# A change to a kernel

A Trainium2 kernel in raw Bass. Each change is traced through the code before it is run; then its result is given, and at the end why.

## The inputs

The reference program's inputs, by name, type and shape:

~~~text
L0_attn_a_x: float32 [4, 1024, 256]
L0_attn_a_w_qkv: float32 [256, 768]
L0_attn_a_b_qkv: float32 [768]
L0_attn_a_w_out: float32 [256, 256]
L0_attn_a_b_out: float32 [256]
L0_attn_b_log_dt: float32 [256]
L0_attn_b_A_real_log: float32 [256, 64]
L0_attn_b_A_imag: float32 [256, 64]
L0_attn_b_C_real: float32 [256, 64]
L0_attn_b_C_imag: float32 [256, 64]
L0_attn_b_D: float32 [256]
L0_attn_b_W_out: float32 [256, 512]
L0_attn_b_b_out: float32 [512]
L0_ffn_w_gate: float32 [704, 256]
L0_ffn_w_up: float32 [704, 256]
L0_ffn_w_down: float32 [256, 704]
~~~

## The kernel

This version passes the check below. Parts that the changes do not touch are left out, as marked.

~~~python
from contextlib import ExitStack
import numpy as np
import concourse.bass as bass
from concourse import mybir
F32 = mybir.dt.float32
BF16 = mybir.dt.bfloat16
I32 = mybir.dt.int32
ALU = mybir.AluOpType
ACT = mybir.ActivationFunctionType
AX = mybir.AxisListType
P = 128
BATCH, SEQ, D = 4, 1024, 256
DT = D // P
TPB = SEQ // P
NT = BATCH * TPB
HEADS, HD = 16, 16
HALF_WINDOW = 32
QW = 32
KW = QW + 2 * HALF_WINDOW
WPT = P // QW
QT = 64
KT = QT + 2 * HALF_WINDOW
TPT = P // QT
VC = HD + 1
FIRST_REGION = 48128
FF = 704
FFT = -(-FF // P)
# ... lines 28 to 38 left out
VALS, PARTS, TURNS = 4, 2, 3
MODES = 64
CH = 64
CPT = P // CH
SUB = CH // 2
NCHUNK = SEQ // CH
LA, LB = 32, 32
HC = 16
GN = HC * LB
GCH = D // HC
ROW = SEQ + P
TW = SEQ + CH
G, RING = 2, 6
CPB = 8
EPS = 1e-5
NEG = -1e30
# ... lines 55 to 58 left out
TWO_PI = 6.283184
ONES = float(np.array([0x3F803F80], np.uint32).view(np.float32)[0])
B_QKV, B_OUT, B_S4 = 0, 3 * D, 4 * D
LEAD = 7
# ... lines 63 to 80 left out
def hybrid_block_kernel(nc, a, out):
    pe, act, dve, pool, sp = nc.tensor, nc.scalar, nc.vector, nc.gpsimd, nc.sync
    with ExitStack() as ctx:
# ... lines 84 to 88 left out
        banks = ctx.enter_context(nc.psum_tensor("banks", [P, 8, 512], F32))
        x = sb("x", [P, NT, D], F32)
        wgu = sb("w_gate_up", [P, 2, DT, 2, FF], BF16)
        wdn = sb("w_down", [P, 2, FFT, D], BF16)
        wqkv = sb("w_qkv", [P, 2, DT, 3 * D], BF16)
        wout = sb("w_out", [P, 2, DT, D], BF16)
        ws4 = sb("w_s4", [P, 2, DT, 2 * D], BF16)
        bias3 = sb("bias3", [3, 3 * D + D + 2 * D], BF16)
        ones3 = sb("ones3", [3, P], BF16)
        ident = sb("ident", [P, P], F32)
        flip = sb("flip", [P, P], F32)
        identb = sb("identb", [P, P], BF16)
        wmask = sb("wmask", [P, 3, KW], BF16)
        zeros = sb("zeros", [P, HEADS * VC], F32)
        mhalf = sb("mhalf", [P, 1], F32)
        stats = sb("stats", [P, 6, 6], F32)
        mv = sb("mv", [P, 6, 2], F32)
        rstd = sb("rstd", [P, 6, 1], F32)
# ... lines 107 to 114 left out
        b_rows = dram("b_rows", [3, 6 * D], BF16)
        xin = a["x"].rearrange("b (t p) d -> p (b t) d", p=P)
        xout = out.rearrange("b (t p) d -> p (b t) d", p=P)
        with ExitStack() as own:
# ... lines 119 to 137 left out
            g_a, g_k, g_cos, g_sin, g_mag, g_P, g_Q = (sb(f"s4b_{k}", [P, GN], F32, own)
# ... lines 139 to 159 left out
        with ExitStack() as own:
            at_xn = [sb(f"at_xn{i}", [P, D], F32, own) for i in range(2)]
# ... lines 162 to 164 left out
            K = sb("k_stack", [P, 2, HEADS // 2, SEQ + 2 * HALF_WINDOW], BF16, own)
            vt = [sb(f"v_tok{i}", [P, HEADS, VC], F32, own) for i in range(2)]
# ... lines 167 to 171 left out
            kmask = sb("kmask", [KT, 3, P], BF16, own)
# ... lines 173 to 175 left out
        with ExitStack() as own:
            X = sb("s4_x", [P, D, CPT, TPB * BATCH, 2], BF16, own)
            T = [sb(f"s4_t{i}", [P, G, ROW], BF16, own) for i in range(RING)]
# ... lines 179 to 181 left out
        B_ST, B_AV, B_O, B_X, B_QK, B_G = 2, 3, 4, 5, 6, 7
        B_GATE, B_UP, B_GU, B_Z, B_Y, B_D, B_MAG = 0, 1, 2, 3, 4, 5, 6
# ... lines 184 to 192 left out
        def matmul3(o, lhs, rhs, start, stop):
            pe.matmul(o, lhs[0], rhs[0], start=start, stop=False)
            pe.matmul(o, lhs[0], rhs[1], start=False, stop=False)
            return pe.matmul(o, lhs[1], rhs[0], start=False, stop=stop)
# ... lines 197 to 204 left out
        WJOBS = [(r, min(P, FF - r * P)) for r in range(FFT)] + [(r, P) for r in range(DT)]
# ... lines 206 to 213 left out
        def wq_parts(w, half):
            r, rows = WJOBS[w]
# ... lines 216 to 219 left out
        def wq_copies(w, half, v):
            r, rows = WJOBS[w]
            bank = banks[:, B_G, :].rearrange("p (q t) -> p q t", t=P)
            if w < FFT:
                return [(wgu[:, v, :, :, r * P:r * P + rows],
                         bank.rearrange("p (c g) t -> p c g t", c=DT)[:, :, :, 0:rows])]
            if half == 0:
                return [(wdn[:, v, 0:4, r * P:(r + 1) * P], bank)]
            return [(wdn[:, v, 4, r * P:(r + 1) * P], bank[:, 0, :]),
                    (wdn[0:FF % P, v, 5, r * P:(r + 1) * P], bank[0:FF % P, 1, :])]
# ... lines 230 to 248 stand in the diff
                    sp.dma_start(v_rows[b, e:e + HALF_WINDOW, :], zeros[0:HALF_WINDOW, :]).then_inc(s["v_edge"], 16)
            zb = zeros[:].bitcast(BF16)
# ... lines 251 to 263 stand in the diff
                    sp.dma_start(par[:, j, :, dup, :], a[name].rearrange("(t p) n -> p t n", p=P)
                                 ).then_inc(s["par_in"], 16)
            for i, src in ((3, a["w_out"]), (4, a["w_s4"][:, 0:D]), (5, a["w_s4"][:, D:2 * D])):
                sp.wait_ge(s["w_low"], i - 2)
                sp.dma_start(plain[i - 3][:], src.rearrange("(t p) n -> p t n", p=P)).then_inc(s[f"plain_in{i - 3}"], 16)
# ... lines 269 to 271 left out
        def sp_slot(k, u, slot):
            p = k + LEAD - 1
            if u == 0 and 0 <= p < NT:
                bb, t = divmod(p, TPB)
                r0 = HALF_WINDOW + t * P
                sp.wait_ge(s["v_copied"], p + 1)
                sp.dma_start(v_rows[bb, r0:r0 + P, :], vt[p % 2][:].rearrange("p h c -> p (h c)")
                             ).then_inc(s[f"v_row{p % 2}"], 16)
# ... lines 280 to 290 left out
            p = k + LEAD - 2
            if u == 0 and 0 <= p < NT and p % 4 == 3:
                half = p // 4
                sp.wait_ge(s["qk_out"], 128 * (half + 1))
# ... lines 295 to 302 stand in the diff
                        for r, v in enumerate(((0, 1, 0), (0, 0, 1))[w]):
                            src = qk_rows[h, w, v].rearrange("(s e) d t -> e d s t", e=2)[even]
                            p0, c0 = 64 * even + 16 * r, h * (SEQ // 2) + w * HALF_WINDOW
                            dst = Q[p0:p0 + 16] if w == 0 else K[p0:p0 + 16, (half // 2) % 2]
                            sp.dma_start(dst[:, :, c0:c0 + SEQ // 2], src).then_inc(s[f"stacked{h}"], 16)
            n = k - 1
            if u == 2 and 0 <= n < NT:
# ... lines 310 to 313 left out
                for even in range(2):
                    for v in range(2):
                        r0 = HEADS * v + (HEADS // 2) * even
                        sp.dma_start(Q[64 * even + 48 + v:64 * even + 49 + v, :, t * P:(t + 1) * P],
                                     nmaxT[r0:r0 + HEADS // 2, n % 2, :]).then_inc(s[f"max_in{n % 2}"], 16)
            n = k - 1
            if u == 3 and 0 <= n < NT:
# ... lines 321 to 323 left out
                for m in range(max(n - 1, b * TPB), min(n + 2, (b + 1) * TPB)):
                    sp.wait_ge(s[f"v_row{m % 2}"], 16 * (m // 2 + 1))
                if n == 0:
                    sp.wait_ge(s["v_edge"], 16 * 8)
                src = v_rows[b]
                src = bass.AP(tensor=src.tensor, offset=src.offset + t * P * HEADS * VC,
                              ap=[[HEADS * VC, KT], [QT * HEADS * VC, TPT], [1, HEADS * VC]])
                sp.dma_start(vw[n % 2][:], src).then_inc(s[f"v_win{n % 2}"], 16)
            w, j = wq_at(slot + 5)
            if j == 0:
                r, rows = WJOBS[w]
# ... lines 335 to 343 left out
            if j == 7:
                sp.wait_ge(s["kern_low"], c + 1)
                for v in range(2):
                    dst = kern_rev[v, c * HC:(c + 1) * HC, 0:SEQ].rearrange("h (a b) -> a h b", b=LB)
                    sp.dma_start(dst, kh[c % 2][:, v, :].rearrange("p (h b) -> p h b", b=LB)
                                 ).then_inc(s[f"kern_out{c % 2}"], 16)
        def wq_loaded(w):
            return 32 * (w + 1) if w < FFT else 32 * FFT + 16 * (w + 1 - FFT)
        def pool_program():
            step = Count()
# ... lines 354 to 404 stand in the diff
                        pool_f1_rstd((k - 5) // TPB, settle)
                if k == OVER:
# ... lines 407 to 410 left out
                if k >= OVER:
                    pool_feed(0, k - OVER - AHEAD - 1, step)
            for k in range(NT + DOWN + 2):
                if k == 0:
                    pool_f1_rstd(NT // TPB - 1, settle)
                pool_feed(0, k, step)
            pool.wait_ge(s["conv"], D // G)
# ... lines 418 to 423 stand in the diff
        def pool_feed(f, k, step):
            c = f * WSTEPS + k + AHEAD
# ... lines 426 to 450 left out
        def pool_rstd(n, slot, aggr, done, step):
            pool.wait_ge(s[aggr], n % NT + 1)
            if done == "f_rstd" and n >= NT + 2:
                pool.wait_ge(s["f_norm"], n - 1)
            if done == "sp_rstd" and n >= 2:
                pool.wait_ge(s["sp_norm"], n - 1)
            pool.tensor_scalar(rstd[:, slot, :], mv[:, slot, 1:2], EPS, None, ALU.add).then_inc(s["pool_step"], 1)
            pool.wait_ge(s["pool_step"], step.up())
            if done == "at_rstd":
                pool.tensor_tensor(rstd[:, slot, :], rstd[:, slot, :], mhalf[:], ALU.pow).then_inc(s[done], 1)
                return
            pool.tensor_tensor(rstd[:, slot, :], rstd[:, slot, :], mhalf[:], ALU.pow).then_inc(s["pool_step"], 1)
            pool.wait_ge(s["pool_step"], step.up())
            pool.tensor_scalar(nbias[:, slot, :], mv[:, slot, 0:1], rstd[:, slot, :], -1.0, ALU.mult, ALU.mult
                               ).then_inc(s[done], 1)
        def pool_wq(slot):
            w, j = wq_at(slot)
            if j == WQ_ROUND:
                r, rows = WJOBS[w]
# ... lines 470 to 559 left out
        def act_lay(n):
# ... lines 561 to 564 left out
            words = X[:].rearrange("p d j n v -> p (d j n v)").bitcast(F32)
            words = words.rearrange("p (d j n) -> p j d n", d=D, j=CPT)
            src = spread[n % 2][:].rearrange("p j d v -> p (j d v)").bitcast(F32)
            act.activation(words[:, :, :, i * BATCH + b], src.rearrange("p (j d) -> p j d", j=CPT), ACT.Copy
                           ).then_inc(s["x_laid"], 1)
        def act_y_high(n):
# ... lines 571 to 573 left out
            act.activation(yT[n % 2][:, 0], by_tile(banks[:, B_Y, 0:D]), ACT.Copy).then_inc(s["y_high"], 1)
# ... lines 575 to 579 left out
        def act_slot(k, u, slot):
            U = 4 * k + u
            p = k + LEAD
            if slot in W_SLOTS:
                i = W_SLOTS.index(slot)
                dst, c = WPIECES[i]
                act.wait_ge(s[f"plain_in{i % 3}"], 16 * (i // 3 + 1))
                act.activation(dst[:, 0, :, c:c + D], plain[i % 3][:], ACT.Copy).then_inc(s["w_high"], 1)
            if u == 3 and 0 <= k - 3 < NT:
# ... lines 589 to 591 left out
                    act.wait_ge(s["out_proj"], n - 1)
                act.activation(oT[n % 2][:, 0], by_tile(banks[:, B_O, 0:D]), ACT.Copy).then_inc(s["o_high"], 1)
# ... lines 594 to 610 stand in the diff
                    act.wait_ge(s["v_proj"], p - 1)
                act.activation(at_xT[p % 2][:, 0], by_tile(banks[:, B_X, 0:D]), ACT.Copy).then_inc(s["x_high"], 1)
            act_wq(slot)
            act_gen(slot)
            V = U - LAG
            if 0 <= V < UNITS:
# ... lines 617 to 619 left out
                act.activation(pT[V % PT][:], banks[:, B_ST, :].rearrange("p (h t) -> p h t", h=4), ACT.Exp,
                               scale=float(HD) ** -0.5).then_inc(s["exp"], 1)
        def act_wq(slot):
            w, j = wq_at(slot)
            if j == WQ_ABS:
                r, rows = WJOBS[w]
# ... lines 626 to 629 left out
                act.activation(wq_mag[0:rows, 0:n], wq_val[0:rows, 0:n], ACT.Abs, scale=TWO22).then_inc(s["wq_abs"], 1)
            half = wq_half(w, j, WQ_HIGH)
# ... lines 632 to 638 stand in the diff
        def act_gen(slot):
            c, j = gen_at(slot)
            if slot == GEN_SINES:
                act.wait_ge(s["gen_turns"], 1)
                act.activation(er[:], er[:], ACT.Sin, bias=ph[:, 1:2], scale=-TWO_PI)
                act.activation(ei[:], ei[:], ACT.Sin, scale=-TWO_PI).then_inc(s["gen_sines"], 1)
            if j == 3:
# ... lines 646 to 651 left out
                act.activation(g_sin[:], g_sin[:], ACT.Sin, scale=-TWO_PI).then_inc(s["gen_sines"], 1)
            if j == 7:
# ... lines 654 to 656 left out
                act.activation(kh[c % 2][:, 0, :], banks[0:LA, B_G, :], ACT.Copy).then_inc(s["kern_high"], 1)
# ... lines 658 to 699 left out
        def act_double(g):
            if g < D // G and g % 8 == 7:
                act.wait_ge(s[f"ring{g % RING}"], 32 * (g // RING + 1))
                t = T[g % RING]
                act.activation(t[CH:P, :, 0:TW], t[0:CH, :, SUB:SUB + TW], ACT.Copy).then_inc(s["doubled_act"], 1)
        def act_gelu(b):
            dst = y[:, :, b * CPB:(b + 1) * CPB].rearrange("p n c -> p c n")
            act.wait_ge(s["summed"], b + 1)
            act.activation(dst, dst, ACT.Gelu_apprx_tanh).then_inc(s["gelu"], 1)
# ... lines 709 to 723 stand in the diff
            for k in range(NT + DOWN + 2):
                dve_feed1(k)
# ... lines 726 to 778 left out
        def dve_stats(n, slot, done, ready):
            if ready:
                dve.wait_ge(s[ready[0]], ready[1])
            dve.bn_stats(stats[:, slot, :], x[:, n % NT, :]).then_inc(s["dve_step"], 1)
            dve.wait_ge(s["dve_step"], dve_step.up())
            if done == "f_aggr" and n >= NT + 2:
                dve.wait_ge(s["f_rstd"], n - NT - 1)
            if done == "sp_aggr" and n >= 2:
                dve.wait_ge(s["sp_rstd"], n - 1)
            dve.bn_aggr(mv[:, slot, :], stats[:, slot, :]).then_inc(s[done], 1)
# ... lines 789 to 796 stand in the diff
                dve.wait_ge(s["w_high"], i + 1)
                dve.tensor_tensor(dst[:, 1, :, c:c + D], plain[i % 3][:], dst[:, 0, :, c:c + D], ALU.subtract
                                  ).then_inc(s["w_low"], 1)
            if u == 1 and 0 <= k - 3 < NT:
# ... lines 801 to 803 left out
                dve.reciprocal(rs[:, n % 2, :].unsqueeze(2), o[:, :, HD:VC]).then_inc(s["dve_step"], 1)
# ... lines 805 to 813 left out
            if 0 <= U < UNITS:
                scores = banks[:, U % 2, 0:4 * KW].rearrange("p (h k) -> p h k", h=4)
                dve.wait_ge(s["scores"], U + 1)
                dve.tensor_reduce(mx[:, k % 2, 4 * u:4 * u + 4], scores, AX.X, ALU.max).then_inc(s["maxed"], 1)
            if u == 0 and 0 <= k - 1 < NT:
# ... lines 819 to 825 left out
                dve.scalar_tensor_tensor(out=low, in0=mx[:, n % 2, :], scalar=-1.0, in1=high, op0=ALU.mult,
                                         op1=ALU.subtract).then_inc(s["neg_max"], 1)
            if u == 1 and 0 <= k - 1 < NT:
# ... lines 829 to 832 left out
                dve.tensor_copy(nmaxT[:, n % 2, :], banks[0:2 * HEADS, 1, 4 * KW:512]).then_inc(s["max_moved"], 1)
            if u == 0 and 0 <= p - 1 < NT:
                pos = ((p - 1) % 4) * P
# ... lines 836 to 860 stand in the diff
                dve.bn_stats(f1_stats[:], x[:, n, :]).then_inc(s["dve_step"], 1)
                dve.wait_ge(s["dve_step"], dve_step.up())
                dve.bn_aggr(f1_mv[:, n, :], f1_stats[:]).then_inc(s["f1_aggr"], 1)
# ... lines 864 to 869 stand in the diff
                dve.tensor_copy(bpart[:, k, :], bcol[:]).then_inc(s["dve_step"], 1)
                dve.wait_ge(s["dve_step"], dve_step.up())
                if k < 2:
                    dve.tensor_tensor(bcol[:], bcol[:], bpart[:, k, :], ALU.subtract).then_inc(s["dve_step"], 1)
                    dve.wait_ge(s["dve_step"], dve_step.up())
            dve.memset(rs[:, 0, :], 0.0).then_inc(s["b_split"], 1)
        def dve_wq(slot):
# ... lines 877 to 879 left out
            r, rows = WJOBS[w]
# ... lines 881 to 907 left out
            if half is not None:
                dve.wait_ge(s["wq_high"], wq_rounds(w) + half + 1)
                for (dst, src), (high, _) in zip(wq_copies(w, half, 1), wq_copies(w, half, 0)):
                    ins = dve.tensor_tensor(dst, src, high, ALU.subtract)
                ins.then_inc(s["wq_low"], 1)
        def dve_gen(slot):
# ... lines 914 to 931 left out
            if j == 4:
                dve.wait_ge(s["gen_sines"], c + 2)
                dve.tensor_tensor(v3(g_cos), v3(g_cos), by_h(al), ALU.mult)
                dve.tensor_tensor(v3(g_sin), v3(g_sin), by_h(be), ALU.mult).then_inc(s["gen_parts"], 1)
            if j == 5:
                dve.wait_ge(s["gen_parts"], c + 1)
                dve.tensor_tensor(g_P[:], g_cos[:], g_sin[:], ALU.add).then_inc(s["gen_sum"], 1)
            if j == 6:
                dve.tensor_tensor(g_Q[:], g_Q[:], g_mag[:], ALU.mult).then_inc(s["gen_q"], 1)
                dve.wait_ge(s["gen_sum"], c + 1)
                dve.tensor_tensor(g_P[:], g_P[:], g_k[:], ALU.mult).then_inc(s["gen_prod"], 1)
        def dve_kern_low(slot):
            c, j = gen_at(slot - 1)
            if j == 7:
                dve.wait_ge(s["kern_high"], c + 1)
                dve.tensor_tensor(kh[c % 2][:, 1, :], banks[0:LA, B_G, :], kh[c % 2][:, 0, :], ALU.subtract
                                  ).then_inc(s["kern_low"], 1)
        def dve_gen_setup():
            def settle(ins):
# ... lines 951 to 957 stand in the diff
                yield settle(dve.tensor_scalar(k, k, MAGIC, None, ALU.subtract))
                yield settle(dve.scalar_tensor_tensor(out=r, in0=k, scalar=-0.693359375, in1=r, op0=ALU.mult, op1=ALU.add))
# ... lines 960 to 962 left out
                for c in (720.0, 120.0, 24.0, 6.0, 2.0, 1.0):
                    yield settle(dve.scalar_tensor_tensor(out=q, in0=q, scalar=1 / c, in1=r, op0=ALU.add, op1=ALU.mult))
# ... lines 965 to 972 stand in the diff
            for i in range(3):
                yield settle(dve.tensor_copy(parts[i], dvec[:]))
                if i < 2:
                    yield tt(dvec[:], dvec[:], parts[i], ALU.subtract)
            yield settle(dve.tensor_scalar(acc, parts[0], ident[0:3, 0:1], None, ALU.mult))
            yield settle(dve.scalar_tensor_tensor(out=acc, in0=parts[1], scalar=ident[0:3, 1:2], in1=acc, op0=ALU.mult,
                                                  op1=ALU.add))
            yield dve.scalar_tensor_tensor(out=dsel[:], in0=parts[2], scalar=ident[0:3, 2:3], in1=acc, op0=ALU.mult,
                                           op1=ALU.add).then_inc(s["d_split"], 1)
# ... lines 982 to 997 stand in the diff
            yield settle(dve.scalar_tensor_tensor(out=dre[:], in0=dt, scalar=-1.0, in1=mar, op0=ALU.mult, op1=ALU.mult))
            yield tt(th[:], dt, pn[:, 1, :], ALU.mult)
            yield settle(dve.tensor_scalar(t1, th[:], float(1 / (2 * np.pi)), MAGIC, ALU.mult, ALU.add))
            yield settle(dve.tensor_scalar(t1, t1, MAGIC, None, ALU.subtract))
# ... lines 1002 to 1007 left out
            yield settle(dve.scalar_tensor_tensor(out=f32[:], in0=f[:], scalar=float(LB), in1=t1, op0=ALU.mult,
                                                  op1=ALU.subtract))
            yield settle(dve.tensor_scalar(dre32[:], dre[:], float(LB), None, ALU.mult))
            for dst, phase in ((er[:], ph[:, 0:1]), (ei[:], 0.0)):
                yield settle(dve.tensor_scalar(dst, f[:], phase, MAGIC, ALU.add, ALU.add))
# ... lines 1013 to 1018 stand in the diff
            yield tt(ei[:], ei[:], re, ALU.mult)
            yield settle(dve.tensor_scalar(er[:], er[:], 1.0, None, ALU.subtract))
            Ai, Cr, Ci = pn[:, 1, :], pn[:, 2, :], pn[:, 3, :]
# ... lines 1022 to 1097 left out
        def dve_sum(b):
            src = banks[:, b % 4, :].rearrange("p (c n v) -> p c n v", c=CPB, v=2)
# ... lines 1100 to 1102 left out
        def pe_program():
# ... lines 1104 to 1114 left out
            for k in range(-AHEAD - 3, NT + DOWN):
# ... lines 1116 to 1118 left out
                if 0 <= n < NT:
# ... lines 1120 to 1126 left out
                    for cc in range(DT):
                        ins = matmul3(o, (yT[n % 2][:, 0, cc], yT[n % 2][:, 1, cc]), (ws4[:, 0, cc], ws4[:, 1, cc]),
# ... lines 1129 to 1131 left out
                if 0 <= n < NT:
# ... lines 1133 to 1138 left out
                    for cc in range(DT):
                        ins = pe.transpose(banks[:, B_Y, cc * P:(cc + 1) * P], y[:, n % TPB * BATCH + n // TPB, cc * P:(cc + 1) * P],
# ... lines 1141 to 1146 left out
        def pe_slot(k, u, slot):
            U = 4 * k + u
            p = k + LEAD
            if slot in PAR_SLOTS:
# ... lines 1151 to 1156 left out
                for j in range(2):
                    for t in range(DT):
                        ins = pe.transpose(banks[:, B_G, j * D + t * P:j * D + (t + 1) * P],
# ... lines 1160 to 1172 left out
            if u == 1 and 0 <= k - 4 < NT:
# ... lines 1174 to 1176 left out
                for c in range(DT):
                    ins = matmul3(banks[:, B_O, D:2 * D], (oT[n % 2][:, 0, c], oT[n % 2][:, 1, c]),
                                  (wout[:, 0, c], wout[:, 1, c]), False, c == DT - 1)
                ins.then_inc(s["out_proj"], 1)
            if u == 2 and p < NT:
# ... lines 1182 to 1184 left out
                for c in range(DT):
                    ins = pe.transpose(banks[:, B_X, c * P:(c + 1) * P], at_xn[p % 2][:, c * P:(c + 1) * P], ident[:])
                ins.then_inc(s["x_turned"], 1)
# ... lines 1188 to 1193 left out
            if u == 2 and 0 <= k - 3 < NT:
# ... lines 1195 to 1199 left out
                for c in range(DT):
                    ins = pe.transpose(banks[:, B_O, c * P:(c + 1) * P], flat[:, c * P:(c + 1) * P], ident[:])
                ins.then_inc(s["o_turned"], 1)
# ... lines 1203 to 1211 left out
        def pe_dense():
            pe.wait_ge(s["qk_low"], NT)
            for _ in range(DENSE):
                pe.matmul(banks[:, B_QK, :].rearrange("p (h t) -> p h t", h=4), identb[:],
                          kmask[:, 1, :].unsqueeze(1).to_broadcast([KT, 4, P]), start=True, stop=True, skip_group_check=True)
        def pe_scores(U):
# ... lines 1218 to 1223 stand in the diff
                    pe.wait_ge(s["stacked1"], 192 * (n // 8 + 1))
            if U >= 2:
                pe.wait_ge(s["maxed"], U - 1)
# ... lines 1227 to 1233 left out
            for hh in range(4):
                h2, p0 = 4 * kk + hh, 64 * even
                for g in range(WPT):
                    q0 = t * P + g * QW
                    ins = pe.matmul(banks[g * QW:(g + 1) * QW, U % 2, hh * KW:(hh + 1) * KW],
                                    Q[p0:p0 + 48, h2, q0:q0 + QW], K[p0:p0 + 48, b % 2, h2, q0:q0 + KW],
                                    start=False, stop=True, skip_group_check=True)
            ins.then_inc(s["scores"], 1)
        def pe_scores_T(V):
# ... lines 1243 to 1245 left out
            if q == 0:
                pe.wait_ge(s[f"max_in{n % 2}"], 64 * (n // 2 + 1))
                if n == 0:
                    pe.wait_ge(s["kmask"], 1)
# ... lines 1250 to 1254 left out
            for hh in range(4):
                h2, p0 = 4 * kk + hh, 64 * even
                for g in range(TPT):
                    q0 = t * P + g * QT
                    ins = pe.matmul(banks[:, B_ST, hh * P + g * QT:hh * P + (g + 1) * QT],
                                    K[p0:p0 + 50, b % 2, h2, q0:q0 + KT], Q[p0:p0 + 50, h2, q0:q0 + QT],
                                    start=False, stop=True, skip_group_check=True)
            ins.then_inc(s["scoresT"], 1)
        def pe_av(U):
            n, q = divmod(U, 4)
            even, kk = divmod(q, 2)
            pe.wait_ge(s["exp"], U + 1)
# ... lines 1267 to 1270 left out
            for hh in range(4):
                h = 2 * (4 * kk + hh) + even
                for g in range(TPT):
                    ins = pe.matmul(banks[g * QT:(g + 1) * QT, B_AV, h * VC:(h + 1) * VC],
                                    pT[U % PT][:, hh, g * QT:(g + 1) * QT], vw[n % 2][:, g, h * VC:(h + 1) * VC],
                                    start=(q == 0 and hh == 0), stop=True, skip_group_check=True)
            ins.then_inc(s["av"], 1)
        def pe_project(p):
            xT = at_xT[p % 2]
            pe.wait_ge(s["x_low"], p + 1)
            if p == 0:
                pe.wait_ge(s["w_low"], 3)
                pe.wait_ge(s["b_back"], 16)
            else:
                pe.wait_ge(s["qk_low"], p)
            for w in range(2 * DT):
                pe.matmul(banks[:, B_QK, w * P:(w + 1) * P], bias3[:, B_QKV + w * P:B_QKV + (w + 1) * P], ones3[:],
# ... lines 1288 to 1303 stand in the diff
            if half is not None:
                r, rows = WJOBS[w]
# ... lines 1306 to 1311 left out
                for place, c0, n in wq_parts(w, half):
                    ins = pe.transpose(banks[0:n, B_G, place * P:place * P + rows], wq_mag[0:rows, c0:c0 + n],
                                       ident[0:rows, 0:rows])
                ins.then_inc(s["wq_turned"], 1)
        def pe_gen(slot):
            c, j = gen_at(slot)
            if j == 7:
# ... lines 1319 to 1327 left out
                for hh in range(HC):
                    ins = pe.matmul(bank[:, hh * LB:(hh + 1) * LB], g_P[:, hh * LB:(hh + 1) * LB],
                                    g_Q[:, hh * LB:(hh + 1) * LB], start=False, stop=True, skip_group_check=True)
                ins.then_inc(s["kern_mm"], 1)
# ... lines 1332 to 1356 left out
        def pe_gate_up(m, w, o, c0):
            xT = ffn[m // NT]["wT"][x_step(m) % TURNS]
            cols = slice(c0, c0 + o.shape[1])
            for c in range(DT):
                ins = matmul3(o, (xT[:, 0, c], xT[:, 1, c]), [wgu[:, v, c, w, cols] for v in range(2)],
                              c == 0, c == DT - 1)
            return ins
        def pe_down(m):
# ... lines 1365 to 1369 left out
            for q in range(FFT):
                n = min(P, FF - q * P)
                ins = matmul3(banks[:, B_D, 0:D], [hT[0:n, v, DT + q] for v in range(2)], [wdn[0:n, v, q] for v in range(2)],
                              q == 0, q == FFT - 1)
            ins.then_inc(s["f_down"], 1)
        def pe_conv(b):
# ... lines 1376 to 1379 left out
            for h in range(b * CPB, (b + 1) * CPB):
# ... lines 1381 to 1387 left out
                for w in [0, -1] + list(range(1, NCHUNK - 1)):
                    i0 = max(0, -(-w // 2))
                    u = SEQ - P - CH * w
                    ins = pe.matmul(bank[:, 2 * BATCH * i0:2 * NT], T[g % RING][:, h % G, u:u + P],
                                    X[:, h, w % CPT, 0:NT - BATCH * i0, :].rearrange("p n v -> p (n v)"), start=(w == 0), stop=True,
                                    skip_group_check=True)
                if h % G == G - 1:
# ... lines 1395 to 1403 stand in the diff
                n = c - AHEAD - DOWN
                if n >= 0:
# ... lines 1406 to 1452 left out
        def sp_load(g):
            n = (G - 1) * ROW + TW + SUB
            for v in range(2):
                src = bass.AP(tensor=kern_rev.tensor, offset=kern_rev.offset + (v * D + g * G) * ROW, ap=[[1, SUB], [1, n]])
# ... lines 1457 to 1482 left out
~~~

## The check

Each version is built for the chip and then run in the instruction-level simulator with its race detector on. The run must end, and the outputs must be finite and agree with the reference within bounds. A version can fail by a data race, a semaphore race, a deadlock, NaN or inf, wrong values, a read of memory that it has not written, or a refusal by the build. The simulator fills memory that was never written with NaN and refuses most reads of bytes that still belong to an earlier tile.

## Change 1, to the kernel above

~~~diff
--- before.py
+++ after.py
@@ -230,19 +230,26 @@
         def sp_program():
             for i in range(8):
                 sp.dma_start(x[:, 4 * i:4 * i + 4, :], xin[:, 4 * i:4 * i + 4, :]).then_inc(s[f"x_in{i}"], 16)
-                if i == 1:
+                if i == 0:
                     for name, o, n in (("b_qkv", 0, 6), ("b_out", 6, 2), ("b_s4", 8, 4)):
                         sp.dma_start(bcol[:, o:o + n], a[name].rearrange("(p c) -> p c", c=n)).then_inc(s["b_in"], 16)
+                    for i2 in range(3):
+                        sp.dma_start(plain[i2][:], a["w_qkv"].rearrange("(t p) n -> p t n", p=P)[:, :, i2 * D:(i2 + 1) * D]
+                                     ).then_inc(s[f"plain_in{i2}"], 16)
+                    sp.wait_ge(s["b_split"], 1)
+                    for src, o, n in ((0, B_QKV, 6), (6, B_OUT, 2), (8, B_S4, 4)):
+                        for k in range(3):
+                            sp.dma_start(b_rows[k, o:o + P * n].rearrange("(p c) -> p c", c=n), bpart[:, k, src:src + n]
+                                         ).then_inc(s["b_out"], 16)
+                    sp.dma_start(dvec[:], a["D"].rearrange("(o n) -> o n", o=1).to_broadcast([3, D])).then_inc(s["d_in"], 16)
                     for j, name in enumerate(("A_real_log", "A_imag")):
                         for dup in range(2):
                             sp.dma_start(par[:, j, :, dup, :], a[name].rearrange("(t p) n -> p t n", p=P)
                                          ).then_inc(s["par_in"], 16)
                     sp.dma_start(ldt[:, 0, :], a["log_dt"].rearrange("(o n) -> o n", o=1).to_broadcast([P, D])
                                  ).then_inc(s["ldt_in"], 16)
-                    sp.dma_start(dvec[:], a["D"].rearrange("(o n) -> o n", o=1).to_broadcast([3, D])).then_inc(s["d_in"], 16)
-                    for i2 in range(3):
-                        sp.dma_start(plain[i2][:], a["w_qkv"].rearrange("(t p) n -> p t n", p=P)[:, :, i2 * D:(i2 + 1) * D]
-                                     ).then_inc(s[f"plain_in{i2}"], 16)
+                    sp.wait_ge(s["b_out"], 16 * 9)
+                    sp.dma_start(bias3[:], b_rows[:]).then_inc(s["b_back"], 16)
             sp.wait_ge(s["zeros"], 1)
             for b in range(BATCH):
                 for e in (0, SEQ + HALF_WINDOW):
@@ -251,13 +258,6 @@
             for v in range(2):
                 sp.dma_start(kern_rev[v, :, SEQ:ROW].rearrange("(p c) z -> p c z", p=P),
                              zb[:, 0:2 * P].rearrange("p (c z) -> p c z", c=2)).then_inc(s["kern_pad"], 16)
-            sp.wait_ge(s["b_split"], 1)
-            for src, o, n in ((0, B_QKV, 6), (6, B_OUT, 2), (8, B_S4, 4)):
-                for k in range(3):
-                    sp.dma_start(b_rows[k, o:o + P * n].rearrange("(p c) -> p c", c=n), bpart[:, k, src:src + n]
-                                 ).then_inc(s["b_out"], 16)
-            sp.wait_ge(s["b_out"], 16 * 9)
-            sp.dma_start(bias3[:], b_rows[:]).then_inc(s["b_back"], 16)
             sp.wait_ge(s["par_moved"], 1)
             for j, name in enumerate(("C_real", "C_imag")):
                 for dup in range(2):
@@ -295,8 +295,7 @@
                 if half >= 2:
                     sp.wait_ge(s["scoresT"], 16 * (half - 1))
                 else:
-                    sp.wait_ge(s["const"], 1)
-                    sp.wait_ge(s["k_ones"], 2)
+                    sp.wait_ge(s["k_edges"], 1)
                 h = half % 2
                 for w in range(2):
                     for even in range(2):
@@ -354,51 +353,25 @@
             def settle(ins):
                 ins.then_inc(s["pool_step"], 1)
                 pool.wait_ge(s["pool_step"], step.up())
-            pool.memset(zeros[:], 0.0).then_inc(s["zeros"], 1)
-            for t in (ident, flip, identb, wmask):
-                settle(pool.memset(t[:], 0.0))
-            settle(pool.memset(ones3[:], 1.0))
-            settle(pool.memset(mhalf[:], -0.5))
-            for t, base, stride in ((ident, 0, -1), (identb, 0, -1), (flip, 1 - P, 1)):
-                settle(pool.affine_select(out=t[:], in_=t[:], compare_op=ALU.not_equal, fill=1.0, base=base,
-                                          pattern=[[stride, P]], channel_multiplier=1))
-            for v in range(3):
-                for g in range(WPT):
-                    rows = wmask[QW * g:QW * (g + 1), v, :]
-                    settle(pool.affine_select(out=rows, in_=rows, compare_op=ALU.is_ge, fill=NEG, base=0,
-                                              pattern=[[1, KW]], channel_multiplier=-1))
-                    settle(pool.affine_select(out=rows, in_=rows, compare_op=ALU.is_ge, fill=NEG,
-                                              base=2 * HALF_WINDOW, pattern=[[-1, KW]], channel_multiplier=1))
-            settle(pool.memset(wmask[0:QW, 0, 0:HALF_WINDOW], NEG))
-            settle(pool.memset(wmask[P - QW:P, 2, KW - HALF_WINDOW:KW], NEG))
-            for b in range(2):
-                for e in (0, SEQ + HALF_WINDOW):
-                    settle(pool.memset(K[:, b, :, e:e + HALF_WINDOW], 0.0))
-            for i in range(2):
-                settle(pool.memset(vt[i][:], 1.0))
-            settle(pool.memset(wdn[FF % P:P, :, FFT - 1, :], 0.0))
-            for t, v in ((half_re[0:64, 0:1], 1.0), (half_re[64:P, 0:1], 0.0), (half_re[0:64, 1:2], 0.0),
-                         (half_re[64:P, 1:2], 1.0), (ph[:, 0:1], 0.25), (ph[:, 1:2], 0.25 * TWO_PI),
-                         (ph[0:64, 2:3], 0.25), (ph[64:P, 2:3], 0.0), (ph[0:64, 3:4], 0.25 * TWO_PI),
-                         (ph[64:P, 3:4], 0.0), (e31[:], 0.0), (drow[:], 0.0), (e31[:, LA - 1:LA], 1.0)):
-                settle(pool.memset(t, v))
-            settle(pool.iota(cnti[:], pattern=[[-1, LB]], base=LB - 1, channel_multiplier=0))
-            pool.memset(stats[:], 0.0).then_inc(s["const"], 1)
-            settle(pool.memset(kmask[:], 0.0))
-            for v in range(3):
-                keys = kmask[:, v, :].rearrange("p (g q) -> p g q", q=QT)
-                settle(pool.affine_select(out=keys, in_=keys, compare_op=ALU.is_ge, fill=NEG, base=0,
-                                          pattern=[[0, TPT], [-1, QT]], channel_multiplier=1))
-                settle(pool.affine_select(out=keys, in_=keys, compare_op=ALU.is_ge, fill=NEG,
-                                          base=2 * HALF_WINDOW, pattern=[[0, TPT], [1, QT]], channel_multiplier=-1))
-            settle(pool.memset(kmask[0:HALF_WINDOW, 0, 0:QT], NEG))
-            pool.memset(kmask[KT - HALF_WINDOW:KT, 2, P - QT:P], NEG).then_inc(s["kmask"], 1)
-            pool.wait_ge(s["kmask"], 1)
+            def signal(ins, name):
+                ins.then_inc(s[name], 1)
+                pool.wait_ge(s[name], 1)
+            for v, c in ((ident, 0.0), (ones3, 1.0), (mhalf, -0.5)):
+                settle(pool.memset(v[:], c))
+            settle(pool.affine_select(out=ident[:], in_=ident[:], compare_op=ALU.not_equal, fill=1.0, base=0,
+                                      pattern=[[-1, P]], channel_multiplier=1))
+            signal(pool.memset(stats[:], 0.0), "const")
+            pool_rstd(0, 0, "at_aggr", "at_rstd", step)
+            pool.wait_ge(s["at_rstd"], 1)
+            setup = pool_setup(settle, signal)
             for k in STEPS:
                 for u in range(4):
                     slot = 4 * (k + LEAD) + u
-                    if u == 0 and k + LEAD < NT:
-                        pool_rstd(k + LEAD, (k + LEAD) % 2, "at_aggr", "at_rstd", step)
+                    if u == 0 and k + LEAD + 1 < NT:
+                        pool_rstd(k + LEAD + 1, (k + LEAD + 1) % 2, "at_aggr", "at_rstd", step)
+                        pool.wait_ge(s["at_rstd"], k + LEAD + 2)
+                    for _ in range(POOL_PER_SLOT):
+                        next(setup, None)
                     pool_wq(slot)
                     pool_gen(slot)
                     if u == 0 and k >= 5 and (k - 5) % TPB == TPB - 1 and k - 5 < NT - TPB:
@@ -418,6 +391,51 @@
             pool_clear(1)
             for k in range(-AHEAD - 2, NT + 3):
                 pool_feed(1, k, step)
+        def pool_setup(settle, signal):
+            yield signal(pool.memset(zeros[:], 0.0), "zeros")
+            yield settle(pool.memset(vt[0][:], 1.0))
+            yield signal(pool.memset(vt[1][:], 1.0), "v_ones")
+            for t, v in ((half_re[0:64, 0:1], 1.0), (half_re[64:P, 0:1], 0.0), (half_re[0:64, 1:2], 0.0),
+                         (half_re[64:P, 1:2], 1.0), (ph[:, 0:1], 0.25), (ph[:, 1:2], 0.25 * TWO_PI),
+                         (ph[0:64, 2:3], 0.25), (ph[64:P, 2:3], 0.0), (ph[0:64, 3:4], 0.25 * TWO_PI),
+                         (ph[64:P, 3:4], 0.0)):
+                yield settle(pool.memset(t, v))
+            yield signal(pool.iota(cnti[:], pattern=[[-1, LB]], base=LB - 1, channel_multiplier=0), "gen_const")
+            words = K[:].rearrange("p b h t -> p (b h t)").bitcast(F32).rearrange("p (r t) -> p r t", r=HEADS)
+            for r in range(0, HEADS, 4):
+                for p0 in (32, 96):
+                    yield settle(pool.memset(words[p0:p0 + 32, r:r + 4, HALF_WINDOW // 2:(HALF_WINDOW + SEQ) // 2], ONES))
+            for b in range(2):
+                for e in (0, SEQ + HALF_WINDOW):
+                    ins = pool.memset(K[:, b, :, e:e + HALF_WINDOW], 0.0)
+                    yield signal(ins, "k_edges") if b and e else settle(ins)
+            for t in (identb, wmask):
+                yield settle(pool.memset(t[:], 0.0))
+            yield settle(pool.affine_select(out=identb[:], in_=identb[:], compare_op=ALU.not_equal, fill=1.0, base=0,
+                                            pattern=[[-1, P]], channel_multiplier=1))
+            for v in range(3):
+                for g in range(WPT):
+                    rows = wmask[QW * g:QW * (g + 1), v, :]
+                    yield settle(pool.affine_select(out=rows, in_=rows, compare_op=ALU.is_ge, fill=NEG, base=0,
+                                                    pattern=[[1, KW]], channel_multiplier=-1))
+                    yield settle(pool.affine_select(out=rows, in_=rows, compare_op=ALU.is_ge, fill=NEG,
+                                                    base=2 * HALF_WINDOW, pattern=[[-1, KW]], channel_multiplier=1))
+            yield settle(pool.memset(wmask[0:QW, 0, 0:HALF_WINDOW], NEG))
+            yield signal(pool.memset(wmask[P - QW:P, 2, KW - HALF_WINDOW:KW], NEG), "wmask")
+            for t, v in ((e31[:], 0.0), (drow[:], 0.0), (e31[:, LA - 1:LA], 1.0), (kmask[:], 0.0)):
+                yield settle(pool.memset(t, v))
+            for v in range(3):
+                keys = kmask[:, v, :].rearrange("p (g q) -> p g q", q=QT)
+                yield settle(pool.affine_select(out=keys, in_=keys, compare_op=ALU.is_ge, fill=NEG, base=0,
+                                                pattern=[[0, TPT], [-1, QT]], channel_multiplier=1))
+                yield settle(pool.affine_select(out=keys, in_=keys, compare_op=ALU.is_ge, fill=NEG,
+                                                base=2 * HALF_WINDOW, pattern=[[0, TPT], [1, QT]], channel_multiplier=-1))
+            yield settle(pool.memset(kmask[0:HALF_WINDOW, 0, 0:QT], NEG))
+            yield signal(pool.memset(kmask[KT - HALF_WINDOW:KT, 2, P - QT:P], NEG), "kmask")
+            yield signal(pool.memset(wdn[FF % P:P, :, FFT - 1, :], 0.0), "wdn_zero")
+            yield settle(pool.memset(flip[:], 0.0))
+            yield settle(pool.affine_select(out=flip[:], in_=flip[:], compare_op=ALU.not_equal, fill=1.0, base=1 - P,
+                                            pattern=[[1, P]], channel_multiplier=1))
         def pool_clear(f):
             for i in range(PARTS):
                 pool.memset(ffn[f]["st"][i][:], 0.0).then_inc(s["f_clear"], 1)
@@ -594,17 +612,17 @@
             if u == 0 and 0 <= p - 1 < NT:
                 n = p - 1
                 pos = (n % 4) * P
+                act.wait_ge(s["v_proj"], n + 1)
+                act.wait_ge(s["v_ones"], 1)
+                if n >= 2:
+                    act.wait_ge(s[f"v_row{n % 2}"], 16 * (n // 2))
+                act.activation(vt[n % 2][:, :, 0:HD], banks[:, B_X, D:2 * D].rearrange("p (h d) -> p h d", h=HEADS),
+                               ACT.Copy).then_inc(s["v_copied"], 1)
                 act.wait_ge(s["qk_proj"], n + 1)
                 if n >= 4:
                     act.wait_ge(s["qk_out"], 128 * (n // 4))
                 act.activation(qk[:, :, :, 0, pos:pos + P], banks[:, B_QK, :].rearrange("p (w c t) -> p w c t", w=2, c=DT),
                                ACT.Copy).then_inc(s["qk_high"], 1)
-                act.wait_ge(s["v_proj"], n + 1)
-                act.wait_ge(s["const"], 1)
-                if n >= 2:
-                    act.wait_ge(s[f"v_row{n % 2}"], 16 * (n // 2))
-                act.activation(vt[n % 2][:, :, 0:HD], banks[:, B_X, D:2 * D].rearrange("p (h d) -> p h d", h=HEADS),
-                               ACT.Copy).then_inc(s["v_copied"], 1)
             if u == 2 and p < NT:
                 act.wait_ge(s["x_turned"], p + 1)
                 if p >= 2:
@@ -632,7 +650,7 @@
             if half is not None:
                 act.wait_ge(s["wq_turned"], wq_rounds(w) + half + 1)
                 if w == FFT and half == 0:
-                    act.wait_ge(s["const"], 1)
+                    act.wait_ge(s["wdn_zero"], 1)
                 for dst, src in wq_copies(w, half, 0):
                     ins = act.activation(dst, src, ACT.Copy)
                 ins.then_inc(s["wq_high"], 1)
@@ -709,15 +727,14 @@
         dve_step = Count()
         def dve_program():
             setup = dve_gen_setup()
-            words = K[:].rearrange("p b h t -> p (b h t)").bitcast(F32)
-            words = words.rearrange("p (r t) -> p r t", r=HEADS)
-            for p0 in (32, 96):
-                dve.memset(words[p0:p0 + 32, :, HALF_WINDOW // 2:(HALF_WINDOW + SEQ) // 2], ONES).then_inc(s["k_ones"], 1)
+            dve_bias_split()
+            dve.wait_ge(s["const"], 1)
+            dve_stats(0, 0, "at_aggr", ("x_in0", 16))
             for k in STEPS:
                 for u in range(4):
                     slot = 4 * (k + LEAD) + u
                     dve_slot(k, u, slot)
-                    for _ in range(SETUP_PER_SLOT):
+                    for _ in range(SETUP_AT[slot] if slot < len(SETUP_AT) else SETUP_PER_SLOT):
                         next(setup, None)
                 if k >= OVER:
                     dve_feed1(k - OVER - AHEAD - 1)
@@ -789,8 +806,6 @@
         def dve_slot(k, u, slot):
             U = 4 * k + u
             p = k + LEAD
-            if slot == 1:
-                dve_bias_split()
             if slot - 1 in W_SLOTS:
                 i = W_SLOTS.index(slot - 1)
                 dst, c = WPIECES[i]
@@ -836,25 +851,21 @@
                 dve.wait_ge(s["qk_high"], p)
                 dve.tensor_tensor(qk[:, :, :, 1, pos:pos + P], banks[:, B_QK, :].rearrange("p (w c t) -> p w c t", w=2, c=DT),
                                   qk[:, :, :, 0, pos:pos + P], ALU.subtract).then_inc(s["qk_low"], 1)
-            if u == 0 and p < NT:
-                if p == 0:
-                    dve.wait_ge(s["const"], 1)
-                dve_stats(p, p % 2, "at_aggr", (f"x_in{p // 4}", 16))
+            if u == 0 and p + 1 < NT:
+                dve_stats(p + 1, (p + 1) % 2, "at_aggr", (f"x_in{(p + 1) // 4}", 16))
+            if slot == 0:
+                dve_norm(0)
             if u == 3 and 0 <= k - 3 < NT:
                 n = k - 3
                 dve.wait_ge(s["o_high"], n + 1)
                 dve.tensor_tensor(oT[n % 2][:, 1], by_tile(banks[:, B_O, 0:D]), oT[n % 2][:, 0], ALU.subtract
                                   ).then_inc(s["o_low"], 1)
-            if u == 1 and p < NT:
-                dve.wait_ge(s["at_rstd"], p + 1)
-                if p >= 2:
-                    dve.wait_ge(s["x_turned"], p - 1)
-                dve.tensor_scalar(at_xn[p % 2][:], x[:, p, :], mv[:, p % 2, 0:1], rstd[:, p % 2, :],
-                                  ALU.subtract, ALU.mult).then_inc(s["at_norm"], 1)
             if u == 3 and p < NT:
                 dve.wait_ge(s["x_high"], p + 1)
                 dve.tensor_tensor(at_xT[p % 2][:, 1], by_tile(banks[:, B_X, 0:D]), at_xT[p % 2][:, 0], ALU.subtract
                                   ).then_inc(s["x_low"], 1)
+            if u == 3 and p + 1 < NT:
+                dve_norm(p + 1)
             if u == 3 and 0 <= k - 4 < NT:
                 n = k - 4
                 dve.wait_ge(s["a_res"], n + 1)
@@ -864,6 +875,12 @@
             dve_kern_low(slot)
             dve_wq(slot)
             dve_gen(slot)
+        def dve_norm(p):
+            dve.wait_ge(s["at_rstd"], p + 1)
+            if p >= 2:
+                dve.wait_ge(s["x_turned"], p - 1)
+            dve.tensor_scalar(at_xn[p % 2][:], x[:, p, :], mv[:, p % 2, 0:1], rstd[:, p % 2, :],
+                              ALU.subtract, ALU.mult).then_inc(s["at_norm"], 1)
         def dve_bias_split():
             dve.wait_ge(s["b_in"], 48)
             for k in range(3):
@@ -951,7 +968,7 @@
                 ins.then_inc(s["dve_step"], 1)
                 dve.wait_ge(s["dve_step"], dve_step.up())
             def exp(dst, src, n):
-                k, r, q, i = (t[:, 0:n] for t in (g_k, g_cos, g_sin, g_mag))
+                k, r, q, i = (t[:, 0:n] for t in (g_k, g_cos, g_sin, g_a))
                 i = i.bitcast(I32)
                 yield settle(dve.tensor_scalar(r, src, -87.0, 88.0, ALU.max, ALU.min))
                 yield settle(dve.tensor_scalar(k, r, float(1 / np.log(2)), MAGIC, ALU.mult, ALU.add))
@@ -965,8 +982,6 @@
                 yield settle(dve.scalar_tensor_tensor(out=dst, in0=q, scalar=1.0, in1=i.bitcast(F32), op0=ALU.add,
                                                       op1=ALU.mult))
             tt = lambda o, u, v, op: settle(dve.tensor_tensor(o, u, v, op))
-            for _ in range(2 * SETUP_PER_SLOT):
-                yield
             dve.wait_ge(s["d_in"], 16)
             parts = [g_P[0:3, i * P:(i + 1) * P].bitcast(BF16) for i in range(3)]
             acc = t2[0:3]
@@ -982,16 +997,11 @@
             dve.wait_ge(s["par_turned"], 1)
             dve.tensor_copy(pn[:, 0:2].rearrange("p k d -> p (k d)"), banks[:, B_G, :]).then_inc(s["par_moved"], 1)
             yield
+            dve.wait_ge(s["gen_const"], 1)
             settle(dve.tensor_copy(cnt[:], cnti[:]))
             dve.wait_ge(s["par_moved"], 1)
             dve.wait_ge(s["ldt_in"], 16)
             yield settle(dve.tensor_copy(ldt[:, 1, :], pn[:, 0, :]))
-            for _ in range(SETUP_PER_SLOT):
-                yield
-            dve.wait_ge(s["par_turned"], 2)
-            dve.tensor_copy(pn[:, 2:4].rearrange("p k d -> p (k d)"), banks[:, B_G, :]).then_inc(s["par_moved"], 1)
-            dve.wait_ge(s["par_moved"], 2)
-            yield
             both_ = ldt[:].rearrange("p a d -> p (a d)")
             yield from exp(both_, both_, 2 * D)
             dt, mar = ldt[:, 0, :], ldt[:, 1, :]
@@ -1013,6 +1023,10 @@
                 yield settle(dve.scalar_tensor_tensor(out=dst, in0=dst, scalar=MAGIC, in1=f[:], op0=ALU.subtract,
                                                       op1=ALU.subtract))
             yield dve.memset(t1, 0.0).then_inc(s["gen_turns"], 1)
+            dve.wait_ge(s["par_turned"], 2)
+            dve.tensor_copy(pn[:, 2:4].rearrange("p k d -> p (k d)"), banks[:, B_G, :]).then_inc(s["par_moved"], 1)
+            dve.wait_ge(s["par_moved"], 2)
+            yield
             yield from exp(re, dre[:], D)
             dve.wait_ge(s["gen_sines"], 1)
             yield tt(er[:], er[:], re, ALU.mult)
@@ -1218,6 +1232,8 @@
             n, q = divmod(U, 4)
             even, kk = divmod(q, 2)
             b, t = divmod(n, TPB)
+            if U == 0:
+                pe.wait_ge(s["wmask"], 1)
             if q == 0:
                 pe.wait_ge(s[f"stacked{(n // 4) % 2}"], 192 * (n // 8 + 1))
                 if t == 3:
@@ -1288,16 +1304,16 @@
                           start=(w == 0), stop=False, skip_group_check=True)
             v = banks[:, B_X, D:2 * D]
             pe.matmul(v, ones3[:], bias3[:, B_QKV + 2 * D:B_QKV + 3 * D], start=True, stop=False)
+            for c in range(DT):
+                ins = matmul3(v, (xT[:, 0, c], xT[:, 1, c]), (wqkv[:, 0, c, 2 * D:3 * D], wqkv[:, 1, c, 2 * D:3 * D]),
+                              False, c == DT - 1)
+            ins.then_inc(s["v_proj"], 1)
             for w in range(2 * DT):
                 for c in range(DT):
                     for lv, rv in ((0, 0), (0, 1), (1, 0)):
                         ins = pe.matmul(banks[:, B_QK, w * P:(w + 1) * P], wqkv[:, lv, c, w * P:(w + 1) * P], xT[:, rv, c],
                                         start=False, stop=(c == DT - 1 and lv == 1), skip_group_check=True)
             ins.then_inc(s["qk_proj"], 1)
-            for c in range(DT):
-                ins = matmul3(v, (xT[:, 0, c], xT[:, 1, c]), (wqkv[:, 0, c, 2 * D:3 * D], wqkv[:, 1, c, 2 * D:3 * D]),
-                              False, c == DT - 1)
-            ins.then_inc(s["v_proj"], 1)
         def pe_wq(slot):
             w, j = wq_at(slot)
             half = wq_half(w, j, WQ_TURN)
@@ -1395,9 +1411,9 @@
                     ins.then_inc(s["conv"], 1)
         WPIECES = [(wqkv, 0), (wqkv, D), (wqkv, 2 * D), (wout, 0), (ws4, 0), (ws4, D)]
         W_SLOTS = [0, 1, 2, 8, 10, 12]
-        PAR_SLOTS = [1, 3]
-        SETUP_PER_SLOT = 5
-        GEN_SINES = 10
+        PAR_SLOTS = [1, 6]
+        SETUP_PER_SLOT, SETUP_AT, POOL_PER_SLOT = 3, [8, 4, 4, 4], 4
+        GEN_SINES = 13
         def sp_rest():
             for c in range(WSTEPS):
                 sp_turn(c)
~~~

### Trace

1. Hunks in order.
   - `sp_program`: the `b_*` loads, the three `plain` loads, the `b_split` wait, nine `b_rows` stores, `dvec`, `par`, `ldt` and the `bias3` load all move under `i == 0`.
   - `sp_slot`: `const` and `k_ones` become `k_edges`.
   - `pool_program`: a short prologue up to `const`, `pool_rstd(0)`, and the rest becomes generator `pool_setup`, 4 yields per slot. `pool_rstd` runs one tile ahead. New semaphores: `v_ones`, `gen_const`, `k_edges`, `wmask`, `wdn_zero`.
   - `act_slot`: the `vt` copy moves before the `qk` copy. `act_wq` waits `wdn_zero`.
   - `dve_program`: the K ones memset goes to Pool, bias split and `dve_stats(0)` come first, and setup runs at 8, 4, 4, 4, then 3 per slot.
   - `dve_slot`: stats and norm are one tile early.
   - `dve_gen_setup`: `exp` scratch `g_mag` becomes `g_a`, the idle yields go, and the second `par_turned` copy moves after `gen_turns`.
   - PE: a `wmask` wait, V matmuls before Q/K. Constants `PAR_SLOTS`, `SETUP_*`, `GEN_SINES`.

2. Can the start lock up? SP waits `b_split`. DVE's first act is `dve_bias_split`, whose wait is `b_in` 48, three DMAs issued before SP's wait. Nine stores give `b_out` 144 = `16 * 9`. DVE then needs `const` (Pool's prologue, no waits on others) and `x_in0`. Pool's `pool_rstd(0)` waits `at_aggr` 1, given by `dve_stats(0)`. `x_in1` to `x_in7` follow `bias3` on SP, before the `zeros` wait. No cycle closes here.

3. Slot 0. DVE does `dve_stats(1)`, so `at_aggr` reaches 2, then `dve_norm(0)` waits `at_rstd` 1, already on its way. Pool's `pool_rstd(1)` waits 2, and its own wait `k + LEAD + 2` = 2 matches. At p = 10, DVE u = 0 makes stats 11, Pool makes `at_rstd` 12, and u = 3 runs `dve_norm(11)`, which waits 12. The last is p + 1 = 31. Counts agree.

4. Are `mv` and `rstd` overwritten early? Slot parity 0 is rewritten by stats(2) at DVE slot 4. `dve_norm(0)` is at DVE slot 0, earlier on that in-order queue, with settled instructions between. Pool writes `rstd` only after `at_aggr` 3. For `at_xn`, `dve_norm(p + 1)` waits `x_turned` >= p, so transpose p − 1 is finished, which is the last reader of that parity. PE transpose p needs norm p, which DVE issued at u = 3 of p − 1. Closed.

5. DVE slot 1 waits `par_turned` 1 and `gen_const`. The eight yields of slot 0 are 5 for the parts, 2 for `acc` and 1 for `dsel`, so `par_turned` is met at slot 1, matching `PAR_SLOTS[0]`. `gen_const` is Pool yield 14 (`zeros`, two `vt`, ten memsets, iota), in Pool slot 3. Pool slots 1 to 3 have no printed wait on a later DVE slot, since the next `pool_rstd` is at slot 4. SP loads `C_real` after `par_moved` 1 from DVE slot 1. No cycle in printed lines.

6. K. The view `(r t)` has 16 rows of 544 words; `r:r + 4` over 0, 4, 8, 12 covers all, and words 16 to 527 are columns 32 to 1055. Partitions 32–63 and 96–127 are whole quadrants. The stack DMAs later overwrite rows 32–47 and 96–111. Every memset is settled, and `k_edges` fires only for `b and e`, the last of four. That is Pool yield 26, slot 6; SP first waits with p = 3, slot 20. PE reads the ones after `stacked`, behind those DMAs. Closed by `sp.wait_ge(s["k_edges"], 1)`.

7. Other constants. `identb` and the wmask selects are settled before `wmask`, yield 55, near slot 13; PE's U = 0 is slot 28 and waits. `kmask` keeps its signal and PE wait. `vt` has `v_ones`. `wdn` has `wdn_zero`, waited before ACT's first down-weight copy, and its rows 64–127 are disjoint from the `0:FF % P` write. `ident`, `ones3` and `mhalf` are settled before `const`. `half_re` and `ph` precede `gen_const`.

8. `e31`, `drow` and `flip` get no signal of their own. They finish at yields 58 and 70, slots 14 to 17. Does any reader lack an order? Pool's next `at_rstd` follows them in program order after settled waits, and DVE norm and PE transposes depend on it, so anything after about slot 20 is ordered. Their readers are in omitted lines; printed generation steps follow setup, which ends later than that.

9. The V/QK swap. ACT writes `at_xT[p % 2]` after `v_proj` >= p − 1. That formerly meant all of project p − 2 was done, because V came last. Now Q/K matmuls of p − 2 follow that increment and still read `at_xT`. Is this a race? At u = 0 of the same p, ACT with n = p − 1 runs `act.wait_ge(s["qk_proj"], n + 1)`, so `qk_proj` >= p, before its u = 2 write. Q/K of p − 2, even of p − 1, are finished. DVE's low half follows `x_high`. The weaker wait is covered.

10. PSUM in the swap. ACT now reads B_X while PE runs Q/K in B_QK: bank 5 against bank 6. The Trainium skill on PSUM raises a collision only for the same bank and quadrant. The next B_X writer, transpose p + 1, has its waits in omitted lines; ACT's copy is now earlier, not later. DVE's `x_low` read precedes the project through `x_low`. The V bias has `start=True` and its matmuls `False` in one bank with no other start between; the Q/K matmuls use another bank.

11. `exp` scratch in `g_a`: 512 columns, the size of `n = 2 * D`, and `i` is live only inside one `exp`. `er`, `ei`, `dre` and `ldt` are separate names. The last operation may write `dst` over `i` element for element, which is harmless. Whether chunk 0 writes `g_a` before setup ends is in omitted lines.

12. B_G. The second parameter turn is at PE slot 6, the DVE copy after `gen_turns`, about 42 yields in, near slot 11. `ACT` sines at slot 13 wait `gen_turns`, already issued, so the order is consistent. Weight-turn jobs also use B_G; their start and waits are omitted, so no conflict can be shown.

13. Setup pace. Three yields per slot end setup later than five did, roughly slot 27 against 21 if the omitted tail is moderate. `gen_at` is omitted, so chunk 0's start cannot be compared. This is the main open risk, as a race or wrong tables.

14. Weighing. No printed line gives a certain fault. The riskiest new access is ACT's `at_xT` write after the V/QK swap, closed by ACT's `qk_proj` wait two sub-slots earlier. The residual risk is B_G and chunk-0 timing in omitted lines. The forecast is that the version passes.

Verdict before the run: it passes the check (chance of passing: 66 in 100).

### Result

The version passed the check. It also gave the right result on a Trainium2 chip.

## Why change 1 passed

A near version failed with a data race:

~~~text
RaceCondition: Serialization hazard (Pool instruction with Q7 core 2 writing SBUF partitions 32-47 then Pool instruction with Q7 core 0 writing SBUF partitions 32-47): the earlier instruction is Pool instruction #32 and engine Pool is only synchronized with Pool instructions through #31 when the current instruction issues; two Q7 cores both reading, or both writing, the same 16 SBUF partitions at the same time can corrupt data and hang the Pool engine (seen on trn2 hardware). Make the Pool engine wait for the earlier instruction's completion before it issues the current one.
Earlier instruction:
[cut]
~~~

From that version to this one:

~~~diff
--- before.py
+++ after.py
@@ -363,4 +363,5 @@
             signal(pool.memset(stats[:], 0.0), "const")
             pool_rstd(0, 0, "at_aggr", "at_rstd", step)
+            pool.wait_ge(s["at_rstd"], 1)
             setup = pool_setup(settle, signal)
             for k in STEPS:
@@ -369,4 +370,5 @@
                     if u == 0 and k + LEAD + 1 < NT:
                         pool_rstd(k + LEAD + 1, (k + LEAD + 1) % 2, "at_aggr", "at_rstd", step)
+                        pool.wait_ge(s["at_rstd"], k + LEAD + 2)
                     for _ in range(POOL_PER_SLOT):
                         next(setup, None)
~~~

The place most likely to break is Pool's own queue. `pool_rstd` ends for `at_rstd` with a `pow` on `rstd` that increments `at_rstd` and returns without a Pool wait. The operand starts at partition 0, so core 2 writes partitions 32-47. Some `pool_setup` memsets start elsewhere: `words[p0:p0 + 32, ...]` with `p0` 32 gives partitions 32-47 to core 0.

By count, slots 0 to 3 consume yields 1 to 16. Slot 4 runs `pool_rstd(2)`, and the next yield, 17, is the `r` = 4, `p0` = 32 memset. That matches the message's core 2 then core 0, both writing 32-47, with Pool not yet synchronized with the earlier instruction. The message's visible part does not name the lines, so this pair is likely. Different bytes do not help: the message's rule is about the same 16 partitions.

The passing version adds `pool.wait_ge(s["at_rstd"], k + LEAD + 2)` after the in-loop `pool_rstd`; at slot 4 that waits for 3, exactly the `pow` of tile 2. The setup instructions themselves wait through `settle` or `signal`.

The write-write rule comes from the message. The GPSIMD page supports the basis: consecutive Pool instructions are no barrier between Q7 cores; its printed example is a stale read. The passing version also gave the right result on the chip.

The trace in hindsight. The pass was reached without the real risk. Step 3 checked `k + LEAD + 2` only as a count that cannot lock up, and step 6 noted that "Every memset is settled", but no step asked what orders the unsettled `pow` before the next memset. Step 14 named the `at_xT` write, closed soundly by ACT's `qk_proj` wait. Steps 4, 8, 10, 11, 12 and 13 leaned on left-out lines; "about 42 yields in" and "roughly slot 27 against 21" are estimates. The result settles the open doubts on `g_a`, `B_G` and chunk 0 for this version: no race and right values, in the simulator, and right values on the chip.

To carry over. When Pool setup work is interleaved with other Pool instructions, check each adjacent pair for different start partitions, and require a Pool wait on the earlier one's completion where different Q7 cores would write the same 16 partitions.
